# A change to a kernel

A Trainium2 kernel in raw Bass. Each change is traced through the code before it is run; then its result is given, and at the end why.

## The inputs

The reference program's inputs, by name, type and shape:

~~~text
L0_attn_x: float32 [4, 2048, 512]
L0_attn_W_in: float32 [2048, 512]
L0_attn_conv_w: float32 [1024, 1, 4]
L0_attn_conv_b: float32 [1024]
L0_attn_W_B: float32 [64, 1024]
L0_attn_W_C: float32 [1024, 64]
L0_attn_D_param: float32 [1024]
L0_attn_W_out: float32 [512, 1024]
L0_attn_ln_gamma: float32 [512]
L0_attn_ln_beta: float32 [512]
L0_ffn_gate_w: float32 [8, 512]
L0_ffn_ln_gamma: float32 [512]
L0_ffn_ln_beta: float32 [512]
L0_ffn_fc1s: float32 [8, 2048, 512]
L0_ffn_b1s: float32 [8, 2048]
L0_ffn_fc2s: float32 [8, 512, 2048]
L0_ffn_b2s: float32 [8, 512]
~~~

## The kernel

This version passes the check below. Parts that the changes do not touch are left out, as marked.

~~~python
from contextlib import ExitStack
import concourse.bass as bass
from concourse import mybir
from concourse.alu_op_type import AluOpType as ALU
F32 = mybir.dt.float32
F32R = mybir.dt.float32r
BF16 = mybir.dt.bfloat16
U32 = mybir.dt.uint32
ACT = mybir.ActivationFunctionType
AX = mybir.AxisListType
RADD = bass.bass_isa.ReduceOp.add
P = 128
N, D, C, S, E, F = 8192, 512, 1024, 64, 8, 2048
SEQ = 2048
TB = 512
NB = N // TB
BPS = SEQ // TB
J = TB // P
NT = N // P
KD = D // P
NC_ = C // P
NW = 2 * NC_
FT = F // P
CAP = N // E
XW = D + E
EPS = 1e-5
# ... lines 27 to 33 stand in the diff
        self.nc, self.stack, self.counts = nc, stack, []
    def count(self, name, start=1):
        c = self.stack.enter_context(self.nc.semaphore(name))
        self.counts.append((c, start))
# ... lines 38 to 45 stand in the diff
        self.nc, self.stack, self.counts = nc, stack, counts
        self.count, self.tick = counts.count, counts.tick
        self.ends_at = {}
    def sb(self, name, shape, dt=F32):
        tile = self.stack.enter_context(self.nc.sbuf_tensor(name, shape, dt))
        self.ends_at[name] = self.nc.sbuf_base
        return tile
# ... lines 53 to 56 left out
class RowEnds:
    def __init__(self, m, t, banks):
# ... lines 59 to 65 left out
        self.gamma = m.sb("ln_g", [P, D])
# ... lines 67 to 72 left out
        self.row_scale = m.sb("row_scale", [P, NT])
        self.row_shift = m.sb("row_shift", [P, NT])
# ... lines 75 to 91 left out
        self.d_tick = m.tick("m_dtick")
    def load_x(self, sp, b, j, first_turn=False):
# ... lines 94 to 96 left out
    def store(self, sp, b, j):
        sp.wait_ge(self.c_fin, b * J + j + 1 + 1)
        sp.dma_start(self.out[b, j], self.res[j][:, :]).then_inc(self.c_st[j], 16)
    def twice_scale(self, pool, b):
        pool.wait_ge(self.c_s, b * J + 1)
        pool.sem_inc(self.p_tick, 1)
        pool.tensor_copy(self.twice[:, :], self.row_scale[:, bass.ds(b * J, J)]).then_inc(self.c_tw, 1)
        pool.wait_ge(self.c_tw, 2 * b + 1 + 1)
        pool.sem_inc(self.p_tick, 1)
        pool.tensor_scalar(self.twice[:, :], self.twice[:, :], 1.0, None, ALU.add).then_inc(self.c_tw, 1)
    def normal_rows(self, act, b, j):
        act.wait_ge(self.c_xt[j], 16 * (b + 1) + 1)
        act.wait_ge(self.c_po, b * J + 1)
        here = bass.ds(b * J + j, 1)
        act.activation(self.xn_rows[j][:, :], self.x_rows[j][:, :], ACT.Identity, bias=self.row_shift[:, here],
                       scale=self.row_scale[:, here]).then_inc(self.c_nr, 1)
    def sum_rows(self, act, b, j):
        act.wait_ge(self.c_nr, b * J + j + 1 + 1)
        act.wait_ge(self.c_tw, 2 * b + 2 + 1)
        here = bass.ds(b * J + j, 1)
        act.activation(self.x_rows[j][:, :], self.x_rows[j][:, :], ACT.Identity, bias=self.row_shift[:, here],
                       scale=self.twice[:, j:j + 1]).then_inc(self.c_s, 1)
    def add_beta(self, pool, b, j):
        pool.wait_ge(self.c_s, b * J + j + 1 + 1)
        pool.tensor_tensor(self.x_rows[j][:, :], self.x_rows[j][:, :], self.beta[:, :],
                           ALU.add).then_inc(self.c_sb, 1)
    def inverse_std(self, pool, b):
# ... lines 124 to 126 left out
        pool.sem_inc(self.p_tick, 1)
        pool.tensor_scalar(self.std[:, :], self.mv[:, :, 1], EPS, None, ALU.add).then_inc(self.c_eps, 1)
        pool.wait_ge(self.c_eps, b + 1 + 1)
        pool.tensor_tensor(self.rstd[:, :], self.std[:, :], self.half[:, :], ALU.pow).then_inc(self.c_rs, 1)
    def take(self, dve, b, j):
# ... lines 132 to 134 left out
        dve.tensor_tensor(self.res[j][:, :], self.po[j][:, :], self.xn_rows[j][:, :],
                          ALU.add).then_inc(self.c_po, 1)
    def statistics(self, dve, b, j):
        n = b * J + j
        dve.wait_ge(self.c_po, n + 1 + 1)
        dve.wait_ge(self.c_mv, b * J + 1)
        dve.bn_stats(self.stats[:, j, :], self.res[j][:, :]).then_inc(self.c_bn, 1)
        dve.wait_ge(self.c_bn, n + 1 + 1)
        dve.wait_ge(self.c_rs, b + 1)
        dve.wait_ge(self.c_fin, b * J + 1)
        dve.sem_inc(self.d_tick, 1)
        dve.bn_aggr(self.mv[:, j, :], self.stats[:, j, :]).then_inc(self.c_mv, 1)
    def scale(self, dve, b, j):
# ... lines 148 to 150 left out
        dve.scalar_tensor_tensor(out=self.res[j][:, :], in0=self.res[j][:, :], scalar=self.mv[:, j, 0:1],
                                 in1=self.gamma[:, :], op0=ALU.subtract, op1=ALU.mult).then_inc(self.c_g, 1)
    def finish(self, dve, b, j):
# ... lines 154 to 156 left out
        dve.wait_ge(self.c_sb, n + 1 + 1)
        dve.scalar_tensor_tensor(out=self.res[j][:, :], in0=self.res[j][:, :], scalar=self.rstd[:, j:j + 1],
# ... lines 159 to 164 stand in the diff
        self.c_row_end = m.count("g_nb")
        self.c_gate_t = m.count("g_t")
# ... lines 167 to 172 left out
        self.c_tl = m.count("m_tl")
        self.c_t = m.count("m_t")
# ... lines 175 to 181 stand in the diff
        self.wc_hh = m.sb("wc_hh", [P, C], F32R)
        self.wc_lh = m.sb("wc_lh", [P, C], F32R)
# ... lines 184 to 186 left out
def stage_gate(mem, t, gates, ident, w, ends, ew, banks, sums):
    R = 4
    NG = NB // R
# ... lines 190 to 212 stand in the diff
    c_raw = ends.c_raw
    c_wh = m.count("g_wh")
    c_wl = sums.c_in_low
    c_gd = sums.c_gate_rows
    c_xs = sums.c_xt_store
# ... lines 218 to 231 left out
    c_sl = sums.c_small_low
    c_ta = sums.c_tanh
# ... lines 234 to 252 stand in the diff
        pe.wait_ge(c_sr, b + 1 + 1)
        pe.wait_ge(c_ta, b + 1)
        pe.sem_inc(t_tick, 1)
# ... lines 256 to 259 left out
    def turn_tanh(act, b):
        act.wait_ge(c_sc, b + 1 + 1)
# ... lines 262 to 268 stand in the diff
        turn_scores(pe, NB - 1)
    def end_tanh(act):
        turn_tanh(act, NB - 1)
    def sync(sp):
        def load_raw(b, i, first=False):
            if not first:
                sp.wait_ge(c_wl, b - R + 1 + 1)
            sp.dma_start(w_raw[i][:, :], t["w_in"][:, bass.ds(b, 1), :].rearrange("p o d -> p (o d)")
                         ).then_inc(c_raw[i], 16)
        def load_x(b, i):
            sp.dma_start(xt[i][:, :, :], x_v[at(b)]).then_inc(c_x[i], 16)
        def store_xt(b, i):
            sp.wait_ge(c_tc, (b + 1) * KD + 1)
            sp.dma_start(xs_v[at(b)], xnt[i][:, :, :]).then_inc(c_xs[i], 16)
        def group(h, first=False, last=False):
            for i in range(R):
# ... lines 285 to 300 stand in the diff
        with sp.Fori(1, NG - 2) as h:
            group(h)
# ... lines 303 to 307 left out
        sp.dma_start(w.cb[:, :], t["conv_b"]).then_inc(c_win, 16)
        sp.dma_start(w.dp[:, :], t["d_param"]).then_inc(c_win, 16)
# ... lines 310 to 316 stand in the diff
        pool.wait_ge(c_id, 0 + 1)
        pool.memset(ident[:, :], 0.0).then_inc(c_id, 1)
        pool.memset(half[:, :], -0.5).then_inc(c_id, 1)
        pool.wait_ge(c_id, 2 + 1)
        pool.affine_select(out=ident[:, :], in_=ident[:, :], compare_op=ALU.not_equal, fill=1.0,
                           base=0, pattern=[[-1, P]], channel_multiplier=1).then_inc(c_id, 1)
        def turn(b, i):
            here = bass.ds(at(b) * J, J)
            pool.wait_ge(c_mv, (b + 1) * J + 1)
            pool.wait_ge(c_rs, b + 1)
            if type(b) is not int or b >= 2:
                pool.wait_ge(c_xn, (b - 1) * J + 1)
            pool.sem_inc(p_tick, 1)
            pool.tensor_scalar(std[:, :], mv[i % 2][:, :, 1], EPS, None, ALU.add).then_inc(c_eps, 1)
# ... lines 331 to 333 left out
            pool.tensor_tensor(shift[i % 2][:, :], mv[i % 2][:, :, 0], rstd[i % 2][:, :],
                               ALU.mult).then_inc(c_nb, 1)
            pool.wait_ge(c_nb, 4 * b + 1 + 1)
            pool.sem_inc(p_tick, 1)
            pool.tensor_scalar(shift[i % 2][:, :], shift[i % 2][:, :], -1.0, None, ALU.mult).then_inc(c_nb, 1)
            pool.wait_ge(c_nb, 4 * b + 2 + 1)
            pool.sem_inc(p_tick, 1)
            pool.tensor_copy(ends.row_scale[:, here], rstd[i % 2][:, :]).then_inc(c_nb, 1)
            pool.tensor_copy(ends.row_shift[:, here], shift[i % 2][:, :]).then_inc(c_nb, 1)
        def w_low(b, i):
            tile = bass.ds(b, 1)
            pool.wait_ge(c_wh, b + 1 + 1)
            pool.sem_inc(p_tick, 1)
            pool.tensor_tensor(w_l[:, tile, :].rearrange("p o d -> p (o d)"), w_raw[i][:, :],
                               f(w_h[:, tile, :]).rearrange("p o d -> p (o d)"),
                               ALU.subtract).then_inc(c_wl, 1)
        for i in range(R):
            turn(i, i)
            if i > 0:
                w_low(i - 1, i - 1)
        with pool.Fori(1, NG - 1) as h:
            for i in range(R):
                turn(h * R + i, i)
                w_low(h * R + i - 1, (i - 1) % R)
        for i in range(R):
            turn(NB - R + i, i)
            w_low(NB - R + i - 1, (i - 1) % R)
        w_low(NB - 1, R - 1)
# ... lines 362 to 367 left out
    def vector(dve):
        def statistics(b, h, i):
            dve.wait_ge(c_x[i], h * 16 + 16 + 1)
            dve.wait_ge(c_mv, b * J + 1)
            for j in range(J):
                dve.bn_stats(stats[:, j, :], xt[i][:, j, :]).then_inc(c_bn, 1)
            dve.wait_ge(c_bn, (b + 1) * J + 1)
            if type(b) is not int or b >= 2:
                dve.wait_ge(c_nb, (b - 1) * 4 + 1)
                dve.wait_ge(c_xn, (b - 1) * J + 1)
            dve.sem_inc(d_tick, 1)
            for j in range(J):
                dve.bn_aggr(mv[i % 2][:, j, :], stats[:, j, :]).then_inc(c_mv, 1)
        def normalise(b, i):
            dve.wait_ge(c_rs, b + 1 + 1)
            for j in range(J):
                dve.tensor_scalar(xt[i][:, j, :], xt[i][:, j, :], mv[i % 2][:, j, 0:1],
                                  rstd[i % 2][:, j:j + 1], ALU.subtract, ALU.mult).then_inc(c_xn, 1)
        def group(h, first=False, last=False):
            for i in range(R):
                b = h * R + i
                normalise(b, i)
                if first and i == 0:
                    statistics(1, 0, 1)
                if not (last and i >= R - 2):
                    statistics(b + 2, h + 1 if i >= R - 2 else h, (i + 2) % R)
                if not (first and i == 0):
                    gate_values(dve, b - 1)
        statistics(0, 0, 0)
        group(0, first=True)
# ... lines 398 to 400 left out
        dve.tensor_scalar(staged2[:, 3, :], staged2[:, 2, :], INPUT_FACTOR, None,
                          ALU.mult).then_inc(c_id, 1)
# ... lines 403 to 407 left out
    def tensor(pe):
        def group(h, first=False):
            for i in range(R):
                b = h * R + i
                pe.wait_ge(c_xn, (b + 1) * J + 1)
                for k in range(KD):
                    pe.wait_ge(c_tc, ((b - 1) * KD + k + 1 if not (first and i == 0) else 0) + 1)
# ... lines 415 to 418 left out
                if not (first and i == 0):
                    turn_scores(pe, b - 1)
                pe.wait_ge(c_sr, b + 1)
                for k in range(KD):
                    pe.wait_ge(c_tc, b * KD + k + 1 + 1)
                    pe.matmul(pst, gw[:, k, :], xnt[i][:, k, :], start=(k == 0),
                              stop=(k == KD - 1)).then_inc(c_se, 1)
        pe.wait_ge(c_id, 3 + 1)
        pe.wait_ge(c_gw, 16 + 1)
        group(0, first=True)
        with pe.Fori(1, NG) as h:
            group(h)
    def scalar(act):
        def w_high(b, h, i):
            act.wait_ge(c_raw[i], h * 16 + 16 + 1)
            tile = bass.ds(b, 1)
            act.copy(w_h[:, tile, :].rearrange("p o d -> p (o d)"), w_raw[i][:, :]).then_inc(c_wh, 1)
        def group(h, first=False, last=False):
            for i in range(R):
                b = h * R + i
                if last and i == R - 1:
                    w_high(b, h, i)
                if not first:
                    act.wait_ge(c_xs[i], h * 16 + 1)
                for k in range(KD):
                    act.wait_ge(c_t, b * KD + k + 1 + 1)
                    act.copy(xnt[i][:, k, :], pt[k][:, :]).then_inc(c_tc, 1)
                    if last and i == R - 1:
                        act.copy(ew.yt_h[0][:, k, :], pt[k][:, :]).then_inc(c_th, 1)
                if not (first and i == 0):
                    turn_tanh(act, b - 1)
                if not (last and i == R - 1):
# ... lines 451 to 454 left out
        group(0, first=True)
# ... lines 456 to 460 left out
        act.wait_ge(c_id, 4 + 1)
# ... lines 462 to 464 left out
class Experts:
    def __init__(self, m, t, ends):
# ... lines 467 to 474 left out
        self.gamma = m.sb("f_ln_g", [P, D])
# ... lines 476 to 496 left out
        self.p_tick, self.d_tick = ends.p_tick, ends.d_tick
# ... lines 498 to 500 left out
    def take_list(self, pool, g, i):
        pool.wait_ge(self.c_idx, 16 + 1)
        pool.sem_inc(self.p_tick, 1)
        pool.tensor_copy(self.idx_c[i][:, :], self.idx[:, bass.ds(g * J, J)]).then_inc(self.c_ix, 1)
    def gather(self, pool, g, j, i=0):
        pool.wait_ge(self.c_ix, g + 1 + 1)
        pool.wait_ge(self.c_kp, g + 1)
        pool.sem_inc(self.p_tick, 1)
# ... lines 509 to 512 left out
    def gather_gates(self, pool, g, j, i=0):
        pool.wait_ge(self.c_mv, (g + 1) * J + 1)
        pool.sem_inc(self.p_tick, 1)
# ... lines 516 to 519 left out
    def inverse_std(self, pool, g, half):
        for j in range(J):
# ... lines 522 to 524 left out
            pool.sem_inc(self.p_tick, 1)
            pool.tensor_scalar(self.std[:, j:j + 1], self.mv[:, j, 1:2], 1.0 + EPS, EPS * EPS, ALU.mult,
                               ALU.add).then_inc(self.c_eps, 1)
# ... lines 528 to 530 left out
    def statistics(self, dve, g, j):
        n = g * J + j
        dve.wait_ge(self.c_ga[j], 32 * g + 16)
        dve.wait_ge(self.c_mv, n + 1)
        dve.bn_stats(self.stats[:, j, :], self.rows[:, j, 0:D]).then_inc(self.c_bn, 1)
        dve.wait_ge(self.c_bn, n + 1 + 1)
        dve.wait_ge(self.c_nm, g * J + 1)
        dve.sem_inc(self.d_tick, 1)
        dve.bn_aggr(self.mv[:, j, :], self.stats[:, j, :]).then_inc(self.c_mv, 1)
    def normalise(self, dve, g, j):
# ... lines 541 to 545 left out
        dve.scalar_tensor_tensor(out=self.rows[:, j, 0:D], in0=self.rows[:, j, 0:D], scalar=self.mv[:, j, 0:1],
                                 in1=self.gamma[:, :], op0=ALU.subtract, op1=ALU.mult).then_inc(self.c_g, 1)
        dve.wait_ge(self.c_g, n + 1 + 1)
        dve.scalar_tensor_tensor(out=self.rows[:, j, 0:D], in0=self.rows[:, j, 0:D], scalar=self.rstd[:, j:j + 1],
                                 in1=self.beta[:, :], op0=ALU.mult, op1=ALU.add).then_inc(self.c_nm, 1)
# ... lines 551 to 569 left out
class Lists:
    def __init__(self, m, gates, thr, slots_d, ew, sums):
        EN = E * NT
        self.gates, self.thr, self.slots_d, self.ew = gates, thr, slots_d, ew
# ... lines 574 to 584 left out
        self.before = m.sb("l_before", [P, P], BF16)
# ... lines 586 to 595 left out
        self.c_v = m.count("l_v")
# ... lines 597 to 621 left out
    def done(self, dve, ins):
        ins.then_inc(self.c_v, 1)
        self.v += 1
        dve.wait_ge(self.c_v, self.v + 1)
# ... lines 626 to 630 left out
    def running(self, dve, pb, n, run):
        dve.wait_ge(self.c_pre, n + 1)
        for e in range(E):
# ... lines 634 to 636 left out
            if e < E - 1:
                ins.then_inc(self.c_v, 1)
# ... lines 639 to 642 left out
    def plus_before(self, dve, pb, n, run):
        dve.wait_ge(self.c_pre, n + 1)
        dve.wait_ge(self.c_pu, n - 1 + 1)
        dve.tensor_tensor(run[:, :], run[:, :], pb[:, :], ALU.add).then_inc(self.c_pu, 1)
# ... lines 647 to 654 left out
    def add_total(self, dve):
        dve.wait_ge(self.c_pu, 4 + 1)
        total = self.total[:, :].rearrange("p (e o) -> p e o", o=1).to_broadcast([P, E, NT])
        self.done(dve, dve.tensor_tensor(self.by_expert(self.run_eq[:, :]), self.by_expert(self.run_eq[:, :]), total,
                                         ALU.add))
    def only_kept(self, dve, n, run, mask):
        dve.wait_ge(self.c_pu, n + 1)
        self.done(dve, dve.scalar_tensor_tensor(out=run[:, :], in0=run[:, :], scalar=NONE, in1=mask[:, :],
                                                op0=ALU.subtract, op1=ALU.mult))
    def slots(self, dve):
        self.done(dve, dve.scalar_tensor_tensor(out=self.run_gt[:, :], in0=self.run_gt[:, :], scalar=NONE,
                                                in1=self.run_eq[:, :], op0=ALU.add, op1=ALU.add))
# ... lines 667 to 691 left out
    def place(self, pe, pb, i, first, last):
        pe.wait_ge(self.c_hi1, i + 1 + 1)
        pe.wait_ge(self.c_til, (i + 1) * TQ + 1)
        for r in range(TQ):
            for g in range(2):
                ex = slice(g * EG, (g + 1) * EG)
                ins = pe.matmul(pb[:, g * 256:(g + 1) * 256], self.hi1[i % 2][:, r, ex, :].rearrange("p e l -> p (e l)"),
                                self.lov[i % 2][:, r, ex, :, :].rearrange("p e v l -> p (e v l)"),
                                start=first and r + g == 0,
                                stop=last and r == TQ - 1 and g == 1)
        ins.then_inc(self.c_q, 1)
    def gather_up(self, dve, pb, k):
# ... lines 704 to 707 left out
        else:
            dve.wait_ge(self.c_both, k + 1)
            dve.tensor_tensor(both, both, pb[:, :], ALU.add).then_inc(self.c_both, 1)
    def tokens(self, dve):
        dve.wait_ge(self.c_both, HOT_BLOCKS + 1)
        dve.wait_ge(self.c_til, NT + 1)
        for x in range(EG):
            q, w = slice(x * HI, (x + 1) * HI), x * 2 * LO
            dve.scalar_tensor_tensor(out=self.token_f[q, :, :], in0=self.both[q, :, w + LO:w + 2 * LO],
                                     scalar=float(P), in1=self.both[q, :, w:w + LO],
                                     op0=ALU.mult, op1=ALU.add).then_inc(self.c_v, 1)
            self.v += 1
        dve.wait_ge(self.c_v, self.v + 1)
# ... lines 721 to 728 left out
def stage_mixer(mem, t, gates, thr, ident, w, ends, ew, banks, sums, slots_d, gate_ends):
# ... lines 730 to 762 left out
    p_tick, d_tick = ends.p_tick, ends.d_tick
# ... lines 764 to 771 left out
    c_x = m.count("m_x")
    c_hi = m.count("m_hi")
    c_ho = sums.c_ho
    c_ev = m.count("m_ev")
    c_cv = sums.c_cv
# ... lines 777 to 792 left out
    c_ge = m.count("m_ge")
# ... lines 794 to 802 left out
    def sync(sp):
# ... lines 804 to 812 left out
        def turn(b):
            sp.wait_ge(c_tl, (b + 1) * KD + 1)
            load_rows(b + 1)
            for j in range(J):
                ends.store(sp, b - 1, j)
# ... lines 818 to 820 left out
            ew.load(sp, 0, i)
        def last_turn(b):
# ... lines 823 to 828 stand in the diff
            ends.load_x(sp, b, 0)
            expert_tile(b, 13)
            expert_tile(b, 14)
            ends.store(sp, b - 1, 1)
            ends.load_x(sp, b, 1)
            expert_tile(b, 15)
            ends.store(sp, b - 1, 2)
            ends.load_x(sp, b, 2)
            ends.store(sp, b - 1, 3)
# ... lines 838 to 849 left out
            load_raw(4 + c)
        for c in range(4, NC_):
            store_wo(c)
        with sp.Fori(1, LAST) as b:
            turn(b)
        for dst, src in ((ew.gamma, t["f_ln_g"]), (ew.beta, t["f_ln_b"])):
            sp.dma_start(dst[:, :], src.to_broadcast([P, D])).then_inc(ew.c_small, 16)
        last_turn(LAST)
    def gpsimd(pool):
        pool.wait_ge(sums.c_gate_t, NB * KD + 1)
# ... lines 860 to 868 left out
        pool.tensor_scalar(cand[:, :], thr[:, :], step[:, 0:1], None, ALU.add).then_inc(c_cand, 1)
        def w_low(c):
            pool.wait_ge(c_wh, c + 1 + 1)
            pool.tensor_tensor(wo[:, c % WO, 1, :], w_raw[c % 4][:, :], f(wo[:, c % WO, 0, :]),
                               ALU.subtract).then_inc(c_wl, 1)
        def halo_in(b, c, first_turn=False):
# ... lines 875 to 879 left out
            if not (first_turn and c < 2):
                pool.wait_ge(c_cv, TAPS * (n - 1) + 1)
                pool.wait_ge(c_ho, n - 1 + 1)
            pool.sem_inc(p_tick, 1)
            pool.tensor_copy(xin[c % 2][:, 0:3], halo[:, c, :]).then_inc(c_hi, 1)
        def halo_out(b, c):
            n = b * NC_ + c
            pool.wait_ge(c_x, n + 1 + 1)
            pool.wait_ge(c_hi, n + 1 + 1)
            pool.sem_inc(p_tick, 1)
            pool.tensor_copy(halo[:, c, :], xin[c % 2][:, TB:TB + 3]).then_inc(c_ho, 1)
        def new_sequence(b):
            pool.wait_ge(c_hi, NC_ * b + 1)
            pool.wait_ge(c_ho, NC_ * b + 1)
            pool.sem_inc(p_tick, 1)
            pool.tensor_copy(halo[:, :, :].rearrange("p c o -> p (c o)"), zeros[:, :]).then_inc(c_h0, 1)
        def load_wo(b, c):
            pool.wait_ge(c_ws, 16 * NC_ + 1)
            pool.wait_ge(c_o, b * NC_ + c - WO + 1 + 1)
            pool.sem_inc(p_tick, 1)
            pool.dma_start(wo[:, c % WO, :, :], wo_d[c]).then_inc(c_wo[c % WO], 16)
        def turn(b, last=False):
# ... lines 902 to 905 left out
            for c in range(NC_):
                halo_out(b, c)
                if c + 2 < NC_:
# ... lines 909 to 915 stand in the diff
            pool.wait_ge(c_ul, (b + 1) * NC_ + 1)
            ends.twice_scale(pool, b - 1)
# ... lines 918 to 920 left out
            if last:
# ... lines 922 to 927 stand in the diff
        pool.wait_ge(c_h0, 1 + 1)
# ... lines 929 to 934 left out
        for c in range(NC_):
            w_low(c)
# ... lines 937 to 939 left out
        with pool.Fori(1, NB // BPS - 1) as q:
            new_sequence(q * BPS)
            pool.wait_ge(c_h0, q + 1 + 1)
            pool.sem_inc(p_tick, 1)
# ... lines 944 to 947 left out
        pool.sem_inc(p_tick, 1)
        with pool.Fori(NB - BPS, LAST) as b:
            turn(b)
        turn(LAST, last=True)
    def scalar(act):
# ... lines 953 to 966 left out
        def in_a(b, c, first_turn=False):
            n = b * NC_ + c
            if not (first_turn and c < 2):
                act.wait_ge(c_cv, TAPS * (n - 1) + 1)
                act.wait_ge(c_ho, n - 1 + 1)
            act.wait_ge(c_ag, b * NW + c + 1 + 1)
            act.copy(xin[c % 2][:, 3:3 + TB], ring[c % 2][:, :]).then_inc(c_x, 1)
            act.wait_ge(c_yl, b * NC_ + 1)
            act.activation(u[:, c, :], ring[c % 2][:, :], ACT.Identity, bias=w.cb[:, c:c + 1],
                           scale=w.cw[:, c, 3:4]).then_inc(c_ev, 1)
        def u_pair(b, c):
            n = b * NC_ + c
            act.wait_ge(c_cv, TAPS * (n + 1) + 1)
# ... lines 980 to 990 left out
            act.activation(sg[:, c % SG, :], ring[c % 2][:, :], ACT.Silu).then_inc(c_ev, 1)
# ... lines 992 to 998 stand in the diff
            act.copy(h_hl[0:S, :], h[0:S, :]).then_inc(c_hh, 1)
# ... lines 1000 to 1004 left out
        def turn(b, first_turn=False, hot=None, last=False):
            def side(c):
                if hot is not None:
                    for k, at in enumerate(HOT_AT):
                        if at == START and c == START + k or at >= 0 and at == c:
# ... lines 1010 to 1019 left out
            if not first_turn:
                ends.sum_rows(act, b - 1, 0)
                ends.sum_rows(act, b - 1, 1)
# ... lines 1023 to 1025 left out
            if not first_turn:
                ends.sum_rows(act, b - 1, 2)
                ends.sum_rows(act, b - 1, 3)
# ... lines 1029 to 1052 left out
            for k in range(KD):
# ... lines 1054 to 1059 left out
                elif k >= 1:
                    group_high(k - 1)
# ... lines 1062 to 1069 stand in the diff
        for i in range(4):
            act.wait_ge(sums.c_xt_store[i], 16 * (NB // 4 - i // 3) + 1)
# ... lines 1072 to 1077 left out
        turn(LAST, last=True)
    def vector(dve):
        dve.wait_ge(sums.c_small_in, 16 * 8 + 1)
        dve.wait_ge(c_set, 7 + 1)
        def t_low(n, k, last=False):
# ... lines 1083 to 1085 left out
        def conv(b, c):
# ... lines 1087 to 1090 left out
            for q in range(1, TAPS + 1):
                dve.wait_ge(c_cv, TAPS * n + q - 1 + 1)
                dve.scalar_tensor_tensor(out=u[:, c, :], in0=x_[:, 3 - q:3 - q + TB],
                                         scalar=w.cw[:, c, 3 - q:4 - q], in1=u[:, c, :],
                                         op0=ALU.mult, op1=ALU.add).then_inc(c_cv, 1)
# ... lines 1096 to 1099 left out
        def scan(b):
            dve.wait_ge(c_b, (b + 1) * NC_ + 1)
            dve.wait_ge(c_ho, (b + 1) * NC_ + 1)
# ... lines 1103 to 1105 left out
            dve.tensor_tensor_scan(h, decay[:, 0:1].to_broadcast([P, TB]), pb[:, :], carry[:, 0:1],
                                   ALU.mult, ALU.add).then_inc(c_h, 1)
# ... lines 1108 to 1112 left out
        def y_turn(b, c):
            n = b * NC_ + c
            dve.wait_ge(c_c, n + 1 + 1)
            dve.scalar_tensor_tensor(out=u[:, c, :], in0=u[:, c, :], scalar=w.dp[:, c:c + 1],
                                     in1=pc[:, :], op0=ALU.mult, op1=ALU.add).then_inc(c_y1, 1)
            dve.wait_ge(c_ev, b * NW + NC_ + c + 1 + 1)
            dve.wait_ge(c_y1, n + 1 + 1)
            dve.tensor_tensor(u[:, c, :], u[:, c, :], sg[:, c % SG, :], ALU.mult).then_inc(c_y2, 1)
# ... lines 1121 to 1124 left out
        def count(n):
            dve.wait_ge(c_cand, n + 1 + 1)
            dve.wait_ge(c_cnt, n + 1)
            dve.tensor_tensor(ge, gates[:, :, :],
                              cand[:, :].rearrange("p (e o) -> p e o", o=1).to_broadcast([P, E, NT]),
                              ALU.is_ge).then_inc(c_ge, 1)
            dve.wait_ge(c_ge, n + 1 + 1)
            dve.tensor_reduce(cnt[:, :], ge, AX.X, ALU.add).then_inc(c_cnt, 1)
        def halve(n, sums_at):
            dve.wait_ge(c_tot, n + 1 + 1)
            dve.tensor_scalar(gain[:, :], sums_at[:, 0:E], float(CAP), step[:, 0:1],
                              ALU.is_ge, ALU.mult).then_inc(c_gain, 1)
            dve.wait_ge(c_gain, n + 1 + 1)
            dve.tensor_tensor(thr[:, :], thr[:, :], gain[:, :], ALU.add).then_inc(c_thr, 1)
            dve.tensor_scalar(step[:, :], step[:, :], 0.5, None, ALU.mult).then_inc(c_thr, 1)
            dve.wait_ge(c_thr, 2 * n + 2 + 1)
            dve.tensor_scalar(cand[:, :], thr[:, :], step[:, 0:1], None, ALU.add).then_inc(c_cand, 1)
# ... lines 1142 to 1177 left out
        def hots(k, c):
# ... lines 1179 to 1182 left out
            for i, at in enumerate(HOT_AT):
                if at == c:
# ... lines 1185 to 1189 left out
        def expert_rows(c):
            if 0 <= c < 2:
                ew.statistics(dve, 0, 2 * c)
                ew.statistics(dve, 0, 2 * c + 1)
# ... lines 1194 to 1197 left out
        def turn(b, with_end, side, lag=0):
# ... lines 1199 to 1206 left out
            if with_end:
                for j in range(J):
                    ends.take(dve, b - 1, j)
                for j in range(2):
                    ends.statistics(dve, b - 1, j)
# ... lines 1212 to 1214 left out
            if with_end:
                for j in range(2, J):
                    ends.statistics(dve, b - 1, j)
# ... lines 1218 to 1229 left out
            for k in range(NC_ - 5 - lag, KD):
                t_low((b + 1) * KD + k, k, lag > 0)
                if lag:
                    sums.first_low(dve, k - 2)
# ... lines 1234 to 1244 left out
        dve.sem_inc(d_tick, 1)
        with dve.Fori(BPS, 2 * BPS) as b:
            turn(b, True, lambda c: bisect(b, c))
        for b in range(2 * BPS, NB):
            if b % BPS == 0:
                new_sequence(b)
                dve.wait_ge(c_car0, b // BPS + 1 + 1)
                dve.sem_inc(d_tick, 1)
# ... lines 1253 to 1262 left out
    def tensor(pe):
        def in_step(b, r):
            n = b * NW + r
            if r == 0:
                pe.wait_ge(c_tl, (b + 1) * KD + 1)
                if type(b) is int and b == 0:
# ... lines 1269 to 1282 left out
        def chan(b, c):
# ... lines 1284 to 1286 left out
            if c == 0:
                if type(b) is not int:
# ... lines 1289 to 1350 left out
        def hots(k, c):
            for i, at in enumerate(PLACE_AT):
                if at == c:
                    ls.place(pe, pb, k * len(HOT_AT) + i, i == 0, i == len(HOT_AT) - 1)
        def turn(b, first_turn, side, last=False):
# ... lines 1356 to 1395 left out
        def gate_pb(b):
            if type(b) is not int or b <= BISECT_BLOCKS:
# ... lines 1398 to 1411 left out
        turn(LAST, False, lambda c: None, last=True)
# ... lines 1413 to 1419 stand in the diff
    w1h, w1l, w2h, w2l = [], [], [], []
# ... lines 1421 to 1438 left out
    b1 = m.sb("b1", [P, (E + 1) * FT])
    b1c = [m.sb(f"b1c{i}", [P, FT]) for i in range(2)]
    first = m.sb("f_first", [P, J, FT])
# ... lines 1442 to 1445 left out
    all_out = NB * NC_
# ... lines 1447 to 1450 left out
    c_bias = m.count("f_bias")
    c_pad = m.count("f_pad")
    c_b1 = m.count("f_b1")
# ... lines 1454 to 1460 left out
    c_ge = m.count("f_ge")
    c_hh = m.count("f_hh")
    c_hl = m.count("f_hl")
    c_bw = m.count("f_bw")
# ... lines 1465 to 1473 stand in the diff
        for j in range(J):
            ends.store(sp, NB - 1, j)
# ... lines 1476 to 1482 left out
    def gpsimd(pool):
        def hold():
            pool.sem_inc(p_tick, 1)
        pool.wait_ge(sums.c_cv, 3 * all_out + 1)
        for j in range(J):
            pool.dma_start(first[:, j, :], t["b1"][:, 0:FT]).then_inc(c_sc[j], 16)
        pool.memset(b1[:, E * FT:(E + 1) * FT], 0.0).then_inc(c_pad, 1)
# ... lines 1490 to 1499 left out
        def scatter(g, i):
# ... lines 1501 to 1503 left out
            for j in range(J):
                pool.wait_ge(c_rw, g * J + j + 1 + 1)
                hold()
                pool.indirect_dma_start(
                    out=t["out"][:, :], in_=res[j][:, :], in_offset=None, compute_op=ALU.add,
# ... lines 1509 to 1515 stand in the diff
        with pool.Fori(0, E) as e:
# ... lines 1517 to 1527 left out
    def w_low(dve, n, s):
        for q, (r, h, l) in enumerate(((w1r, w1h, w1l), (w2r, w2h, w2l))):
            dve.wait_ge(c_wh, 2 * n + q + 1 + 1)
            dve.tensor_tensor(l[s % 4][:, :], r[:, s % FT, :], f(h[s % 4][:, :]),
                              ALU.subtract).then_inc(c_wl, 1)
    def first_high(act, s):
        act.wait_ge(sums.c_list_out, 16 + 1)
# ... lines 1535 to 1542 stand in the diff
            n = g * FT + s
            act.wait_ge(c_p2, J * (g * FT if s < 2 else n - 1) + 1)
            if i == 0 or s + 2 < FT:
                act.wait_ge(c_w[(s + 2) % FT], e * 32 + 32 + 1)
            else:
                act.wait_ge(c_w[(s + 2) % FT], e * 32 + 64 + 1)
            w_high(act, n + 2, s + 2)
# ... lines 1550 to 1565 stand in the diff
                    act.activation(hid[s % 2][:, :], ph[s % 2][:, :], ACT.Gelu_apprx_tanh,
                                   bias=b1c[i][:, s:s + 1]).then_inc(c_ge, 1)
# ... lines 1568 to 1575 stand in the diff
        def t_low(g, k, i):
            dve.wait_ge(c_th, g * KD + k + 1 + 1)
            dve.tensor_tensor(yt_l[i][:, k, :], pt[k % 2][:, :], f(yt_h[i][:, k, :]),
                              ALU.subtract).then_inc(c_tl, 1)
# ... lines 1580 to 1589 stand in the diff
                ends.statistics(dve, NB - 1, 2 * s + 1)
            elif s < 2 + J:
                ends.scale(dve, NB - 1, s - 2)
                ends.finish(dve, NB - 1, s - 2)
        def pair(e, first=False):
            for i in range(2):
# ... lines 1596 to 1617 stand in the diff
                            dve.wait_ge(ends.c_st[j], 16 * NB + 1)
                        dve.wait_ge(c_sc[j], 16 * g + 16)
                        dve.wait_ge(c_kp, g + 1 + 1)
                        dve.tensor_scalar(res[j][:, :], b2[:, bass.ds(e, 1), :].rearrange("p o d -> p (o d)"),
                                          kept[i][:, j, bass.ds(e, 1)], None, ALU.mult).then_inc(c_bw, 1)
                    if s - 1 in T_AT:
                        t_low(g + 1, T_AT.index(s - 1), 1 - i)
                dve.wait_ge(c_bw, (g + 1) * J + 1)
                for j in range(J):
                    dve.wait_ge(c_p2, J * (g * FT + FT - 2) + 2 * (j + 1) + 1)
# ... lines 1628 to 1639 stand in the diff
    def tensor(pe):
        def three(dst, ah, al, bh, bl, start, stop):
# ... lines 1642 to 1652 left out
        def hidden(g, s, i):
# ... lines 1654 to 1657 left out
            pe.wait_ge(c_ge, (g * FT if s < 2 else n - 1) + 1)
# ... lines 1659 to 1682 left out
        with pe.Fori(0, E) as e:
            for i in range(2):
                g = 2 * e + i
                hidden(g, 0, i)
                for s in range(1, FT - 1):
# ... lines 1688 to 1691 left out
                    if s - 1 in T_AT:
                        trn(g + 1, T_AT.index(s - 1))
                last_shares(g)
    return sync, gpsimd, vector, tensor, scalar
def build(nc, t):
    t["gate_rows"] = nc.dram_tensor("gate_rows", (N, E), F32, kind="Internal").ap()
# ... lines 1698 to 1700 left out
    with ExitStack() as stack:
        counts = Counts(nc, stack)
        m = Mem(nc, stack, counts)
        banks = [stack.enter_context(nc.psum_tensor(name, [P, TB], F32))
                 for name in ("po0", "po1", "po2", "po3", "ring0", "ring1", "pb", "pc")]
        gates = m.sb("gates", [P, E, NT])
# ... lines 1707 to 1714 stand in the diff
                gate = stage_gate(Mem(nc, tiles, counts), t, gates, ident, w, ends, ew, banks, sums)
            with ExitStack() as tiles:
                mixer = stage_mixer(Mem(nc, tiles, counts), t, gates, thr, ident, w, ends, ew, banks, sums, slots_d,
                                    gate[5:])
        with ExitStack() as tiles:
            experts = stage_experts(Mem(nc, tiles, counts), t, ident, ends, ew, banks, sums,
# ... lines 1721 to 1747 left out
SHAPES = {
    "x": (N, D), "gate_w": (P, KD, E), "w_in": (P, NW, KD * P), "conv_w": (P, NC_, 4), "conv_b": (P, NC_),
    "d_param": (P, NC_), "ln_g": (1, D), "ln_b": (1, D), "w_out": (P, NC_, D), "w_c": (S, 2, D), "w_b": (P, NC_ * S),
    "fc1": (E, FT, P, D), "fc2": (E, FT, P, D), "b1": (P, E * FT), "b2": (1, E * D), "f_ln_g": (1, D), "f_ln_b": (1, D),
}
def kernel(**i):
# ... lines 1754 to 1759 left out
    arrays = {
# ... lines 1761 to 1773 left out
        "b1": a["ffn_b1s"].reshape(E, FT, P).transpose(2, 0, 1).reshape(P, E * FT),
# ... lines 1775 to 1785 left out
~~~

## The check

Each version is built for the chip and then run in the instruction-level simulator with its race detector on. The run must end, and the outputs must be finite and agree with the reference within bounds. A version can fail by a data race, a semaphore race, a deadlock, NaN or inf, wrong values, a read of memory that it has not written, or a refusal by the build. The simulator fills memory that was never written with NaN and refuses most reads of bytes that still belong to an earlier tile.

## Change 1, to the kernel above

~~~diff
--- before.py
+++ after.py
@@ -27,7 +27,7 @@
 DECAY, INPUT_FACTOR = 0.95, 0.05
 LO = 32
 HI = CAP // LO
-GATE_GAP = 808
+GATE_GAP = 704
 EXPERT_GAP = 240
 class Counts:
     def __init__(self, nc, stack):
@@ -38,8 +38,8 @@
         return c
     def tick(self, name):
         return self.stack.enter_context(self.nc.semaphore(name))
-    def start(self, sp):
-        for c, start in self.counts:
+    def start(self, sp, counts):
+        for c, start in counts:
             sp.sem_inc(c, start)
 class Mem:
     def __init__(self, nc, stack, counts):
@@ -159,6 +159,7 @@
                                  in1=self.x_rows[j][:, :], op0=ALU.mult, op1=ALU.add).then_inc(self.c_fin, 1)
 class Between:
     def __init__(self, m):
+        begun = len(m.counts.counts)
         self.c_in_low = m.count("g_wl")
         self.c_gate_rows = m.count("g_gd")
         self.c_xt_store = [m.count(f"g_xs{i}") for i in range(4)]
@@ -175,7 +176,8 @@
         self.c_cv = m.count("m_cv")
         self.c_ho = m.count("m_ho")
         self.c_list_out = m.count("l_out")
-        self.first_high = self.first_low = None
+        self.counts = m.counts.counts[begun:]
+        self.first_high = self.first_low = self.first_bias = None
 class MixerWeights:
     def __init__(self, m):
         self.wb = m.sb("wb", [P, NC_, 2 * S], F32R)
@@ -190,23 +192,24 @@
     m = mem
     xt = [m.sb(f"g_x{i}", [P, J, D]) for i in range(R)]
     xnt = [m.sb(f"g_xnt{i}", [P, KD, TB]) for i in range(R)]
-    m.sb("g_gap", [P, GATE_GAP])
-    gv = m.sb("g_gv", [P, J, E])
     stats = m.sb("g_stats", [P, J, 6])
     mv = [m.sb(f"g_mv{i}", [P, J, 2]) for i in range(2)]
     std = m.sb("g_std", [P, J])
     rstd = [m.sb(f"g_rstd{i}", [P, J]) for i in range(2)]
     shift = [m.sb(f"g_shift{i}", [P, J]) for i in range(2)]
     half = m.sb("g_half", [P, J])
+    gw = m.sb("g_gw", [P, KD, E])
+    m.sb("g_gap", [P, GATE_GAP])
+    gv = m.sb("g_gv", [P, NT, E])
     sc_t = m.sb("g_sc_t", [E, TB])
     tanh = m.sb("g_tanh", [P, J * E])
-    gw = m.sb("g_gw", [P, KD, E])
     staged2 = m.over("g_staged2", ends.xn_end, J * D * 4, [P, 4, TB])
     pt = banks[0:KD]
     pst = banks[6][0:E, :]
     psc = banks[7][:, 0:J * E]
     w_raw = ends.res
     w_h, w_l = ew.w1, ew.w2
+    begun = len(m.counts.counts)
     c_id = m.count("g_id")
     c_gw = m.count("g_gw_in")
     c_x = [m.count(f"g_x_in{i}") for i in range(R)]
@@ -234,19 +237,16 @@
     c_v = sums.c_gates
     p_tick, d_tick = ends.p_tick, ends.d_tick
     t_tick = m.tick("g_ttick")
+    own = len(m.counts.counts)
     x_v = t["x"].rearrange("(b j p) d -> b p j d", p=P, j=J)
-    gd_v = t["gate_rows"].rearrange("(b j p) e -> b p j e", p=P, j=J)
+    gd_v = t["gate_rows"].rearrange("(n p) e -> p n e", p=P)
     xs_v = t["xt_rows"].rearrange("b p (k n) -> b p k n", k=KD)
     def at(b):
         return 0 if type(b) is int and b == NB - 1 else b + 1
-    def store(sp, b):
-        sp.wait_ge(c_v, b * 2 + 1 + 1)
-        sp.dma_start(gd_v[at(b)], gv[:, :, :]).then_inc(c_gd, 16)
     def gate_values(dve, b):
         dve.wait_ge(c_ta, b + 1 + 1)
-        dve.wait_ge(c_gd, 16 * b + 1)
         half_tanh = tanh[:, :].rearrange("p (j e) -> p j e", e=E)
-        dve.tensor_scalar(gv[:, :, :], half_tanh, 1.0, 0.5, ALU.add, ALU.mult).then_inc(c_v, 1)
+        dve.tensor_scalar(gv[:, bass.ds(at(b) * J, J), :], half_tanh, 1.0, 0.5, ALU.add, ALU.mult).then_inc(c_v, 1)
         dve.tensor_scalar(gates[:, :, bass.ds(at(b) * J, J)], tanh[:, :].rearrange("p (j e) -> p e j", e=E),
                           1.0, 0.5, ALU.add, ALU.mult).then_inc(c_v, 1)
     def turn_scores(pe, b):
@@ -262,7 +262,8 @@
         act.wait_ge(c_v, b * 2 + 1)
         act.activation(tanh[:, :], psc, ACT.Tanh).then_inc(c_ta, 1)
     def end_store(sp):
-        store(sp, NB - 1)
+        sp.wait_ge(c_v, 2 * NB + 1)
+        sp.dma_start(gd_v, gv[:, :, :]).then_inc(c_gd, 16)
     def end_values(dve):
         gate_values(dve, NB - 1)
     def end_scores(pe):
@@ -285,16 +286,17 @@
                 b = h * R + i
                 sp.wait_ge(c_t, (b + 1) * KD + 1)
                 load_x(NB - R + i if last else b + R, i)
-                if not (first and i == 0):
-                    store(sp, b - 1)
                 store_xt(b, i)
                 load_raw(NB - R + i if last else b + R, i)
         load_x(0, 0)
         sp.dma_start(gw[:, :, :], t["gate_w"]).then_inc(c_gw, 16)
         load_x(1, 1)
-        m.counts.start(sp)
+        m.counts.start(sp, m.counts.counts[begun:own])
+        m.counts.start(sp, sums.counts)
         for i in range(2, R):
             load_x(i, i)
+        m.counts.start(sp, m.counts.counts[:begun - len(sums.counts)])
+        m.counts.start(sp, m.counts.counts[own:])
         for i in range(R):
             load_raw(i, i, True)
         group(0, first=True)
@@ -310,7 +312,6 @@
         sp.dma_start(ends.gamma[:, :], t["ln_g"].to_broadcast([P, D])).then_inc(c_win, 16)
         sp.dma_start(ends.beta[:, :], t["ln_b"].to_broadcast([P, D])).then_inc(c_win, 16)
         for i in range(R):
-            store(sp, NB - R + i - 1)
             if i < R - 1:
                 store_xt(NB - R + i, i)
     def gpsimd(pool):
@@ -823,6 +824,7 @@
             ls.out(sp)
             for i in range(11):
                 expert_tile(b, i)
+            sums.first_bias(sp)
             expert_tile(b, 11)
             expert_tile(b, 12)
             ends.store(sp, b - 1, 0)
@@ -909,7 +911,7 @@
                     halo_in(b, c + 2)
                 if last and c == 3:
                     pool.wait_ge(c_tl, (LAST + 1) * KD + 1)
-                    pool.wait_ge(sums.c_gate_rows, 16 * NB + 1)
+                    pool.wait_ge(sums.c_gate_rows, 16 + 1)
                     ew.take_list(pool, 0, 0)
                 if last and c >= 4:
                     ew.gather(pool, 0, c - 4)
@@ -922,6 +924,7 @@
                 ew.inverse_std(pool, 0, ends.half)
                 for j in range(J):
                     ew.gather_gates(pool, 0, j)
+                ends.twice_scale(pool, b)
             for c in range(WO, NC_):
                 load_wo(b, c)
         new_sequence(0)
@@ -992,7 +995,7 @@
         def h_high(b):
             if type(b) is int and b == 0:
                 act.wait_ge(sums.c_gates, 2 * NB + 1)
-                act.wait_ge(sums.c_gate_rows, 16 * NB + 1)
+                act.wait_ge(sums.c_gate_rows, 16 + 1)
             act.wait_ge(c_c, b * NC_ + 1)
             act.wait_ge(c_h, b + 1 + 1)
             act.copy(h_hh[:, :], h).then_inc(c_hh, 1)
@@ -1062,8 +1065,11 @@
                 if last and k >= 2:
                     sums.first_high(act, k - 2)
                 ends.normal_rows(act, b, k)
+                if last and k >= 1:
+                    ends.sum_rows(act, b, k - 1)
             if last:
                 group_high(KD - 1)
+                ends.sum_rows(act, b, J - 1)
         act.wait_ge(sums.c_small_in, 16 * 8 + 1)
         act.wait_ge(sums.c_small_low, 2 + 1)
         act.wait_ge(sums.c_row_end, 4 * NB + 1)
@@ -1413,7 +1419,7 @@
     return sync, gpsimd, vector, tensor, scalar
 def stage_experts(mem, t, ident, ends, ew, banks, sums, gates_end):
     G = 2 * E
-    T_AT = (9, 11, 12, 13)
+    T_AT = (8, 9, 11, 12)
     m = mem
     def slot(name):
         return m.sb(name, [P, D], F32R)
@@ -1465,9 +1471,6 @@
     c_rw = m.count("f_rw")
     p_tick, d_tick = ew.p_tick, ew.d_tick
     def sync(sp):
-        sp.wait_ge(sums.c_cv, 3 * all_out + 1)
-        sp.wait_ge(sums.c_ho, all_out + 1)
-        sp.dma_start(b1[:, 0:E * FT], t["b1"]).then_inc(c_bias, 16)
         sp.wait_ge(ends.c_o, all_out + 1)
         sp.dma_start(b2[:, :, :].rearrange("p e d -> p (e d)"),
                      t["b2"].to_broadcast([P, E * D])).then_inc(ew.c_small, 16)
@@ -1509,7 +1512,6 @@
                     out_offset=bass.IndirectOffsetOnAxis(ap=idx_c[i][:, j:j + 1], axis=0),
                 ).then_inc(c_sc[j], 16)
         pool.wait_ge(sums.c_t, KD + 1)
-        ends.twice_scale(pool, NB - 1)
         for j in range(J):
             ends.add_beta(pool, NB - 1, j)
         ends.inverse_std(pool, NB - 1)
@@ -1535,8 +1537,19 @@
         act.wait_ge(c_w[s], 32 + 1)
         w_high(act, s, s)
     def first_low(dve, s):
+        if s == 1:
+            dve.wait_ge(c_bias, 16 + 1)
+            bias(dve, 0, 0, 0)
         w_low(dve, s, s)
-    sums.first_high, sums.first_low = first_high, first_low
+    def bias(dve, g, e, i):
+        dve.wait_ge(c_ge, (g - 1) * FT + 1 if type(g) is not int or g else 1)
+        dve.sem_inc(d_tick, 1)
+        dve.tensor_copy(b1c[i][:, :], b1[:, bass.ds(e * FT, FT)]).then_inc(c_b1, 1)
+    def first_bias(sp):
+        sp.wait_ge(sums.c_cv, 3 * all_out + 1)
+        sp.wait_ge(sums.c_ho, all_out + 1)
+        sp.dma_start(b1[:, 0:E * FT], t["b1"]).then_inc(c_bias, 16)
+    sums.first_high, sums.first_low, sums.first_bias = first_high, first_low, first_bias
     def scalar(act):
         def next_high(e, i, s):
             g = 2 * e + i
@@ -1550,16 +1563,12 @@
         def t_high(g, k, i):
             act.wait_ge(c_t, g * KD + k + 1 + 1)
             act.copy(yt_h[i][:, k, :], pt[k % 2][:, :]).then_inc(c_th, 1)
-        for j in range(J):
-            ends.sum_rows(act, NB - 1, j)
         act.wait_ge(ends.c_po, (NB - 1) * J + 1 + 1)
         with act.Fori(0, E) as e:
             for i in range(2):
                 g = 2 * e + i
                 for s in range(FT):
                     n = g * FT + s
-                    if s < FT - 1:
-                        next_high(e, i, s)
                     act.wait_ge(c_hl, (g * FT if s < 2 else n - 1) + 1)
                     act.wait_ge(c_b1, g + 1 + 1)
                     act.wait_ge(c_p1, n + 1 + 1)
@@ -1568,8 +1577,7 @@
                     act.wait_ge(c_p2, J * (g * FT if s < 4 else n - 3) + 1)
                     act.wait_ge(c_ge, n + 1 + 1)
                     act.copy(hid_h[s % 4][:, :], hid[s % 2][:, :]).then_inc(c_hh, 1)
-                    if s == FT - 1:
-                        next_high(e, i, s)
+                    next_high(e, i, s)
                     if s - 1 in T_AT:
                         t_high(g + 1, T_AT.index(s - 1), 1 - i)
     def vector(dve):
@@ -1580,10 +1588,6 @@
         def keep(g, i):
             dve.wait_ge(c_rw, (g - 1) * J + 1)
             ew.keep(dve, g, i)
-        def bias(g, e, i):
-            dve.wait_ge(c_ge, (g - 1) * FT + 1 if type(g) is not int or g else 1)
-            dve.sem_inc(d_tick, 1)
-            dve.tensor_copy(b1c[i][:, :], b1[:, bass.ds(e * FT, FT)]).then_inc(c_b1, 1)
         def tail(s):
             if s < 2:
                 ends.statistics(dve, NB - 1, 2 * s)
@@ -1596,22 +1600,19 @@
                 g = 2 * e + i
                 for s in range(FT):
                     n = g * FT + s
-                    if s < FT - 1:
-                        w_low(dve, n + 2, s + 2)
-                    if 3 <= s < 3 + J:
-                        ew.statistics(dve, g + 1, s - 3)
                     dve.wait_ge(c_hh, n + 1 + 1)
                     dve.tensor_tensor(hid_l[s % 4][:, :], hid[s % 2][:, :], f(hid_h[s % 4][:, :]),
                                       ALU.subtract).then_inc(c_hl, 1)
-                    if s == FT - 1:
-                        w_low(dve, n + 2, s + 2)
+                    if 3 <= s < 3 + J:
+                        ew.statistics(dve, g + 1, s - 3)
+                    w_low(dve, n + 2, s + 2)
                     if first and i == 0:
                         tail(s)
                     if 3 <= s < 3 + J:
                         ew.normalise(dve, g + 1, s - 3)
                     if s == J + 3:
                         keep(g + 1, 1 - i)
-                        bias(g + 1, e + i, 1 - i)
+                        bias(dve, g + 1, e + i, 1 - i)
                     if 8 <= s < 8 + J:
                         j = s - 8
                         if first and i == 0:
@@ -1628,12 +1629,10 @@
                     dve.scalar_tensor_tensor(out=res[j][:, :], in0=po[j][:, :],
                                              scalar=kept[i][:, j, bass.ds(e, 1)], in1=res[j][:, :],
                                              op0=ALU.mult, op1=ALU.add).then_inc(c_rw, 1)
-        dve.wait_ge(c_pad, 1 + 1)
-        dve.wait_ge(c_bias, 16 + 1)
-        bias(0, 0, 0)
         for j in range(J):
             ends.take(dve, NB - 1, j)
         dve.wait_ge(ew.c_small, 16 * 3 + 1)
+        dve.wait_ge(c_pad, 1 + 1)
         pair(0, True)
         with dve.Fori(1, E) as e:
             pair(e)
@@ -1707,8 +1706,8 @@
         thr = m.sb("threshold", [P, E])
         ident = m.sb("ident", [P, P])
         ends = RowEnds(m, t, banks)
+        ew = Experts(m, t, ends)
         sums = Between(m)
-        ew = Experts(m, t, ends)
         with ExitStack() as small:
             w = MixerWeights(Mem(nc, small, counts))
             with ExitStack() as tiles:
~~~

### Trace

1. Hunks in order.
 - `GATE_GAP` goes from 808 to 704.
 - `Counts.start` takes a list.
 - `Between` records its own slice as `self.counts` and gains `first_bias`.
 - Gate tiles: `gw` and the statistics tiles move in front of `g_gap`; `gv` grows from [P,J,E] to [P,NT,E].
 - `gate_rows` is stored once from `gv`. The per-block `store`, its waits and the `c_gd` wait in `gate_values` go.
 - Starts are issued in four slices on SP.
 - Waits on `c_gate_rows` drop from `16 * NB + 1` to `16 + 1`.
 - `first_bias` (the `b1` load) moves into the mixer's last turn; `bias(dve, 0, 0, 0)` moves into `first_low`.
 - `twice_scale` and `sum_rows` of the last block move into the mixer's last turn.
 - `T_AT` becomes (8, 9, 11, 12).
 - `next_high` follows the `hid_h` copy; `w_low` follows `hid_l` and the expert statistics.
 - The `c_pad` wait moves after the takes. `Experts` is built before `Between`.

2. Starts: is any semaphore started twice or never? The creation order is now `RowEnds`, `Experts`, `Between`, then the gate from `begun`. The slices are gate `[begun:own]`, `sums.counts`, `[:begun - len(sums.counts)]` and `[own:]`. If `MixerWeights` makes no count (its printed lines only call `m.sb`; lines 184-186 are left out), the third slice is exactly `RowEnds` plus `Experts`. With the old build order it would have taken the wrong end, which is what the swapped lines `ew = Experts(m, t, ends)` and `sums = Between(m)` settle. `sync` runs after every stage is built, as `first_high` already needs, so `[own:]` holds the mixer's and experts' counts.

3. Could a late start release a wait early or block one for ever? Ordinary waits carry `+ 1`, so a missing start only delays. SP waits for nothing between the first `load_x` and the last start. `c_raw` belongs to `ends` and starts before `load_raw(i, i, True)`. For `c_x[0]`, the DMA's 16 and the start's 1 can arrive in either order, and the wait needs 17, the whole sum. Closed.

4. Gate rows: are all of `gv` and `gate_rows` filled correctly? `gate_values(b)` writes columns `at(b) * J` to `at(b) * J + 3`. b=0 gives blocks 4..7, b=14 gives 60..63, b=15 gives 0..3, so 64 columns in all. `"(n p) e -> p n e"` puts row n*128+p at `gv[p, n]`, and n = 4*block + j matches the old `(b j p)`. `end_store` waits `c_v` at 2*16+1 = 33, after both writes of the last block.

5. Was the removed `c_gd` wait still needed? Each slice is written once, so there is no store to protect. The `tanh` reuse is still held by `act.wait_ge(c_v, b * 2 + 1)`. One store adds 16, plus the start gives 17, and both printed consumers wait `16 + 1`. The DMA has 8192 runs of 32 bytes over 16 engines, 512 each, far under the Trainium skill's limit of 65,535 descriptors per engine. Partitions come from dim 0. Closed.

6. Gate layout in raw bytes: xt and xnt end at 65536. Old: gap 3232 puts `gv` at 68768, and the last tile ends at 71456. New: statistics 256 and `gw` 128 give 65920, gap 2816 gives `gv` at 68736, and `tanh` ends at 72960. If the two 16-byte tiles are padded to 32, and `rstd` and `shift` likewise, the new `gv` starts at 68832 instead, past the old start. The overlap with mixer tiles depends on lines 730 to 762, which are left out.

7. Can mixer writes reach the moved tiles too soon? Printed guards: `h_high` for b=0 waits `c_gates` at 33 and `c_gate_rows` at 17, covering the tail tiles. ACT waits `c_row_end` at 4*NB+1, after the pool's last row end. The pool waits `sums.c_gate_t`. `gw`'s last read is the same matmul that reads `xnt[3]`, so any writer ordered after that xnt reader is ordered after `gw`. Which mixer tile lies over each byte cannot be seen; no fault is shown, but the risk stays.

8. `first_bias`: are the bytes of `b1` free? It keeps both waits, `c_cv` at 3*128+1 and `c_ho` at 128+1, so the last conv reads and halo reads are complete. `b1`, `b1c` and `first` are declared next to one another (576+128+256 bytes), and the pool already fills `first` behind the same `c_cv` bound. `b1c[0]` is written by DVE after `c_bias` reaches 17, which carries both waits onward.

9. Can the `c_bias` wait deadlock DVE? `first_low(1)` runs at k=3. Just before it, `first_low(0)` needs `c_wh` from `first_high(0)`, which ACT issues at k=2 after `normal_rows(b, 1)`. That needs `ends.load_x(sp, b, 1)`, which SP issues after `sums.first_bias(sp)`. So the bias load is already issued by then. SP's own wait needs conv and halo work of the last block; conv precedes scan and y work on DVE, and the pool's halo loop precedes its end work. No cycle appears in the printed lines.

10. Bias counting: `bias(dve, 0, 0, 0)` gives `c_b1` = 2, and ACT needs g+2 = 2 at g=0. `c_ge` at 1 is only the start. The pad columns are first needed by the `e + i` = 8 copy, long after the moved `c_pad` wait. Closed.

11. Last-block sums: `sum_rows(act, 15, 0)` comes at k=1 and waits `c_nr` at 62 (60+2) and `c_tw` at 33. The pool's `twice_scale(pool, 15)` waits `c_s` at 61, meaning all four sums of block 14, so `twice` is not overwritten while still read. Its second write then makes `c_tw` = 33.

12. Does the pool reach it without ACT's k=1? Before it stand `ew.inverse_std` and `gather_gates`, needing the expert statistics on DVE. The printed `expert_rows(c)` does the statistics with c = 0 and 1, and ACT's `group_high` copies come from rows normalised after that. Nothing printed makes those statistics wait for ACT's k≥1 work. `load_wo` now follows `twice_scale`, which waits for another engine only on sums of block 14. `sum_rows` overwrites `x_rows[j]` only after `normal_rows` has read it, by `c_nr`. Closed on the printed lines.

13. `T_AT`: k = 0..3 now runs at s = 9, 10, 12, 13 on PE, ACT and DVE alike, all through the same tuple. Normalising of rows 0..3 happens at s = 3..6, earlier on DVE. s = 13 is inside `range(1, FT - 1)`. `pt[k % 2]` alternates as before; `trn`'s waits are left out.

14. Reordered weights: does ACT or DVE starve PE? At step n ACT makes high halves for n+2, while PE's hidden(n+1) uses halves from step n-1. `next_high` waits `c_p2` at J*(n-1)+1, shares up to n-2, so slot (n+2)%4 = (n-2)%4 is free; s<2 waits for the whole previous half. `w_low` is gated by `c_wh`, hence by the same reads. DVE's order `hid_l`, statistics, `w_low` needs only gathers for g+1, which do not wait for the current weights. At s=15 no step changes its place. No cycle.

15. Weighing: every printed semaphore count closes, and no certain fault is met. The riskiest access is the enlarged `gv` and the shifted gate tiles under mixer tiles; the closing lines are `act.wait_ge(sums.c_gate_rows, 16 + 1)` and `c_gates` in `h_high`, with some of the layout unseen. Next comes the early `b1` load, closed by its `c_cv` and `c_ho` waits. The forecast is that the version passes; if it fails, a data race over the gate tail is the likeliest form.

Verdict before the run: it passes the check (chance of passing: 73 in 100).

### Result

The version failed with a semaphore race.

~~~text
SemaphoreRace: Activation (I-12491) waits for semaphore $167 g_t >= 2, which can be met by SP (I-84) (incremented it to 1), PE (I-7264) (incremented it to 2) and also by PE (I-7264) (incremented it to 2), PE (I-7269) (incremented it to 3), PE (I-7274) (incremented it to 4), PE (I-7279) (incremented it to 5): on hardware the wait may pass after either.
~~~

## Trying a fix

The message says that Activation's `act.wait_ge(c_t, b * KD + k + 1 + 1)`, at 2 for b = 0, k = 0, can pass after SP's start and PE's first increment, or on PE's increments without that start. The new `sync` starts `[begun:own]` before `sums.counts`, which holds `g_t`. PE waits only for the gate's own `c_id`, `c_gw` and `c_xn` before its first transposes, so it can increment `g_t` while SP has yet to start it. Before the change `Between` was created ahead of the gate, so one pass started `g_t` before those counts. The repair tried here puts every `sums` start before the starts that release the gate's engines. Exchanging the two calls does that also for `g_nb` and the other `Between` counts, which a new wait on PE would leave out.

~~~diff
--- before.py
+++ after.py
@@ -292,6 +292,6 @@
         sp.dma_start(gw[:, :, :], t["gate_w"]).then_inc(c_gw, 16)
         load_x(1, 1)
+        m.counts.start(sp, sums.counts)
         m.counts.start(sp, m.counts.counts[begun:own])
-        m.counts.start(sp, sums.counts)
         for i in range(2, R):
             load_x(i, i)
~~~

The pool's first memset waits for the start of `c_id`, and PE waits for `c_id` at 4, so `g_t` is started before any transpose. No count is started twice or left out. The late starts of `RowEnds` and `Experts` precede `load_raw` on SP, and later counts are likely first raised behind loads issued after them. The first race may have hidden another, most likely in the shifted gate tiles or the moved last-turn work, so the risk stays considerable. Chance of passing: 70 in 100.

The patched version failed with a data race.

~~~text
RaceCondition: Single-core race (core 0)
WRITE(bis_step) without proper synchronization with prior op READ(g_tanh) which is DVE instruction #222, but this WRITE is only synchronized with DVE instructions through #221.
Prior Instruction I-2736 : DVE TensorScalarPtr wait:S[g_ta]>=16 out=[dt.float32@g_gv_set+480:[[512, 128], [1, 32]]] in=[dt.float32@g_tanh_set:[[32, 128], [1, 32]], 1, 0.5] op0=AluOpType.add reverse0=False op1=AluOpType.mult reverse1=False apply_transpose=False is_tensor_scalar_addr=False is_scalar_tensor_tensor=False is_tensor_tensor_scan=False negate_second_output=False  update:S[g_v]++1
Current Instruction I-1092 :  PL Memset out=[dt.float32@bis_step_set:[[1, 128], [1, 1]]] mode=Const constant=1065353216  update:S[m_set]++1
~~~

### A second try, on top of the first

The first fault is gone; the layout fault it hid now shows. The pool's memset of `bis_step` lies over `g_tanh`, which DVE still reads for block 14: `g_ta` >= 16 is b + 2, and offset 480 is 60 * 8. The pool's printed guard is `c_gate_t`, raised by transposes. The line that set it off is `gv = m.sb("g_gv", [P, NT, E])`: its 2048 bytes push `tanh` some 1600 bytes up. Block 15's tanh is written still later, and a pool wait for all gates would likely deadlock with DVE's `c_set` wait. A repair needs bytes free until then. `ew.gamma` and `ew.beta` are loaded only before the mixer's last turn. Taking both also clears the pushed `sc_t`; changing `GATE_GAP` would rest on unseen tiles.

~~~diff
--- before.py
+++ after.py
@@ -202,6 +202,6 @@
     m.sb("g_gap", [P, GATE_GAP])
     gv = m.sb("g_gv", [P, NT, E])
-    sc_t = m.sb("g_sc_t", [E, TB])
-    tanh = m.sb("g_tanh", [P, J * E])
+    sc_t = ew.beta[0:E, 0:TB]
+    tanh = ew.gamma[:, 0:J * E]
     staged2 = m.over("g_staged2", ends.xn_end, J * D * 4, [P, 4, TB])
     pt = banks[0:KD]
~~~

The gate tail now ends with `gv`, near 70784, below the old end of the live tiles, so `bis_step` is clear. The loads of `ew.gamma` and `ew.beta` follow SP waits on DVE's `c_tl` from blocks long after the last gate values. The new risks are a left-out line that uses those two tiles earlier, and `gv`, live longer, under a mixer tile without the gate-row guard. The work moved into the last turn is still untested. Chance of passing: 64 in 100.

The patched version passed the check.

The patched version passed and was not run on a chip. The run confirms that the exchange of starts and the two moved tiles cure both faults together; moving `sc_t` was not tested alone. The gate now holds `ew.gamma` and `ew.beta`, so their loads must stay late. That nothing in left-out lines uses them earlier was a guess. The first cause's "waits only for" is false: PE also waits on `c_tc` before its first transposes.

## Why change 1 failed

The rule, from the check and the message, is that, where later increments can fill a wait without the start, the start must be ordered against them: it may not be left unordered both with the wait and with the increments that fill it. A wait that needs the whole sum, as on `c_x[0]`, is safe in either order. Before the change, one loop over creation order started `g_t` ahead of `c_id` and `c_gw`, and PE's waits on those ordered it behind.

The exchanged `start` calls restore that order. Only the checker objects for this pair: either way PE's first increment has come, because a missing start can only delay the wait. The Trainium skill's TensorE page has matmuls complete in program order.

The second fault has another rule: a tile may be laid over an earlier stage's bytes only if each write to it is ordered after the last use of the bytes that it touches. `c_gate_t` at its full count shows that block 15's transposes are done. In PE's `group`, `turn_scores(pe, b - 1)` follows those transposes, so block 14's scores, and the tanh and gate values made from them, can come later still. Before the change `tanh` ended lower, and its place was not under the pool's early memset.

The trace in hindsight. Step 3 went wrong. It answered the question of the split starts with "Ordinary waits carry `+ 1`, so a missing start only delays." That holds for the data, but the check also fails a wait that different increments can meet; the step tested that kind of ambiguity only for `c_x[0]`, where 17 needs the whole sum. It did not ask which start each producer had already waited for. The order of the slices, `self.c_gate_t = m.count("g_t")` in `Between`, and PE's `c_id` and `c_gw` waits were all printed. The creation of `c_xn` and `c_tc` is not printed; the message shows that neither ordered the pair.

Step 2 proved only that each semaphore is started once, which is not enough. Step 15's "every printed semaphore count closes" repeats the error.

Step 6 did find that the tail grows, and step 15's fallback, a data race over the gate tail, is the fault that the first one hid. Step 7 fell short there: it let the ACT waits in `h_high` cover the tail, but they do not hold the pool, and it named the pool's `c_gate_t` wait without asking whether that wait covers the last reads of `tanh`. The patched version takes `sc_t` and `tanh` out of the tail.

To carry over. When a change splits or reorders the increments that start semaphores, check each producer whose further increments could meet a wait without the start: some wait before its first increment should depend on a start, a load or another step that is ordered after its own semaphore's start, unless the start is otherwise ordered or its further increments come only after the wait. A `+ 1` in the consumer's wait does not establish that order. When it also lengthens a stage's tiles, check the guard of each engine that writes the next stage's tiles over the new bytes, not of one engine only.
